# A change to a kernel

A Trainium2 kernel in raw Bass. Each change is traced through the code before it is run; then its result is given, and at the end why.

## The inputs

The reference program's inputs, by name, type and shape:

~~~text
dense_ctx: float32 [2048, 16]
ids: int32 [2048, 32]
tbl_0: float32 [125000, 16]
tbl_1: float32 [12500, 16]
tbl_2: float32 [1000, 16]
tbl_3: float32 [1250, 16]
tbl_4: float32 [12500, 16]
tbl_5: float32 [1000, 16]
tbl_6: float32 [1250, 16]
tbl_7: float32 [12500, 16]
tbl_8: float32 [1250, 16]
tbl_9: float32 [12500, 16]
tbl_10: float32 [1250, 16]
tbl_11: float32 [1250, 16]
tbl_12: float32 [1250, 16]
tbl_13: float32 [125000, 16]
tbl_14: float32 [1250, 16]
tbl_15: float32 [12500, 16]
tbl_16: float32 [12500, 16]
tbl_17: float32 [125000, 16]
tbl_18: float32 [12500, 16]
tbl_19: float32 [1250, 16]
tbl_20: float32 [1000, 16]
tbl_21: float32 [12500, 16]
tbl_22: float32 [1000, 16]
tbl_23: float32 [125000, 16]
tbl_24: float32 [12500, 16]
tbl_25: float32 [125000, 16]
tbl_26: float32 [12500, 16]
tbl_27: float32 [1250, 16]
tbl_28: float32 [12500, 16]
tbl_29: float32 [1000, 16]
tbl_30: float32 [125000, 16]
tbl_31: float32 [125000, 16]
W_top1: float32 [208, 512]
b_top1: float32 [512]
W_top2: float32 [512, 256]
b_top2: float32 [256]
W_top3: float32 [256, 1]
L0_rec_W0: float32 [32, 32, 64]
L0_rec_W1: float32 [32, 64, 64]
L0_rec_W2: float32 [32, 64, 64]
~~~

## The kernel

This version passes the check below. Parts that the changes do not touch are left out, as marked.

~~~python
import concourse.bass as bass
from concourse import mybir
from contextlib import ExitStack
F32 = mybir.dt.float32
I32 = mybir.dt.int32
ALU = mybir.AluOpType
ACT = mybir.ActivationFunctionType
AX = mybir.AxisListType
P = 128
B, M, D, H = 2048, 32, 16, 64
NLAYER = 3
TILES = B // P
STEPS = 2 * TILES
CH = 512
DC = CH // P
COLS = 2 * CH
QUAD = 32
FB = 8
WIN = 8
ROWS = P + FB
ROWS_DMAS = 5
DRAM_STEPS = 4
A_TILES = 4
B_TILES = WIN - A_TILES
GROUPS = ((0, 2), (2, 2))
NA, NB_ = 3, 2
POOL_TILES = {1: (0, 2), 2: (4, 4)}
POOL_SLOT = {1: 4, 2: 0}
SLOT_TILES = 2
NSLOT = 4
SLOTS = {0: (("c", 0, 2), ("c", 2, 2)),
         1: (("x", 0, 2), ("x", 2, 2), ("x", 4, 2), ("x", 6, 2), ("s", 2, 2), ("s", 4, 2), ("s", 6, 2)),
         2: (("x", 0, 2), ("x", 2, 2), ("x", 4, 2), ("x", 6, 2), ("s", 0, 2), ("s", 2, 2))}
X_SLOTS = 4
TURN_IN_FIRST = {1: (1, 2)}
TURN_SLOT = {2: 5, 4: 3, 6: 1}
TURN_IN_SECOND = {s: (s // 2 + 1, TURN_SLOT.get(s, 0)) for s in range(2, STEPS - 2, 2)}
AHEAD = 8
IDS = 4
F1, F2 = 512, 256
NB = B // CH
ORDER = [(0, 0), (0, 1)]
for _s in range(STEPS + 1):
    ORDER += [(1, _s)] if _s < STEPS else []
    ORDER += [(0, _s + 1)] if 1 <= _s < STEPS - 1 else []
    ORDER += [(2, _s - 1)] if _s >= 1 else []
RUN = {run: n for n, run in enumerate(ORDER)}
FIRST_SLOT = {run: sum(len(SLOTS[layer]) for layer, _ in ORDER[:n]) for n, run in enumerate(ORDER)}
def x_slots_end(layer, s):
    return FIRST_SLOT[layer, s] + X_SLOTS
def slots_end(layer, s):
    return FIRST_SLOT[layer, s] + len(SLOTS[layer])
def turned(s):
    return 1 + sum(at <= s for at in TURN_IN_FIRST) + sum(at < s for at in TURN_IN_SECOND)
def gathers_issued(s):
    return min(M * TILES, M // 2 * (s + 5) + min(AHEAD, max(0, 2 * (s - 3))))
def row_field(r):
    return r % FB + FB * (r // QUAD % (M // FB))
PARTNER_BLOCKS = tuple((g, lo, hi, shift) for g in range(P // QUAD)
                       for lo, hi, shift in ((0, g, 0), (g, P // QUAD, 1)) if lo < hi)
SINGLE_BLOCKS = tuple((g, i, i + 1, int(i >= g)) for g in range(P // QUAD) for i in range(QUAD // FB))
PATTERN_COPIES = 3 * (P // QUAD) - 1
SECOND_TILE_LEAD = 20
def partner_row(p):
    g, i, u = p // QUAD, p // FB % (QUAD // FB), p % FB
    return QUAD * i + FB + u - (i >= g)
def cin(nc, dense_t, ids, tables, w_top1, b_top1, w_top2, b_top2, w_top3, w0_pair, w0_swap,
        w0_own, w1, w2, rows_dram, z_dram, out):
    ctx = ExitStack()
    with ctx:
        def sb(name, shape, dt=F32):
            return ctx.enter_context(nc.sbuf_tensor(name, shape, dt))
        def ps(name, shape):
            return ctx.enter_context(nc.psum_tensor(name, shape, F32))
        def sem(name):
            return ctx.enter_context(nc.semaphore(name))
# ... lines 77 to 83 left out
        rep_b = [sb(f"rep_b{n}", [P, B_TILES, COLS]) for n in range(NB_)]
        slots = [sb(f"slot{n}", [P, 2, SLOT_TILES, CH]) for n in range(NSLOT)]
        pool_prod = {layer: sb(f"pool_prod{layer}", [P, 2, n, CH]) for layer, (_, n) in POOL_TILES.items()}
        x_sb = {layer: sb(f"x_sb{layer}", [P, 2, CH]) for layer in (1, 2)}
        s_sb = {layer: sb(f"s_sb{layer}", [P, 2, CH]) for layer in (1, 2)}
        relu01 = sb("relu01", [P, P, D])
        relu2 = sb("relu2", [P, P, D])
        z01 = sb("z01", [P, P])
        z2 = sb("z2", [P, P])
        w0_sb = sb("w0_sb", [P, A_TILES, H])
        w0_own_sb = sb("w0_own_sb", [M, H])
        w12_sb = [sb(f"w{n}_sb", [P, 2 * WIN, H]) for n in (1, 2)]
        b1_sb = sb("b1_sb", [P, F1 // P])
        b2_sb = sb("b2_sb", [P, F2 // P])
        wt3 = sb("wt3", [P, F2 // P])
        w0_swap_sb = relu2[:, :, :].rearrange("p b d -> p (b d)")[:, 0:A_TILES * H]\
            .rearrange("p (t k) -> p t k", k=H)
        flat = [rep_a[n][:, :, :].rearrange("p a b -> p (a b)") for n in range(NA)]
        z_all = flat[2][:, 0:2 * B].rearrange("p (l n) -> p l n", l=2)
        flat_b = rep_b[0][:, :, :].rearrange("p a b -> p (a b)")
        wt1 = [flat_b[:, F1 * n:F1 * (n + 1)] for n in range(2)]
        wt2 = flat_b[:, 2 * F1:2 * F1 + 4 * F2].rearrange("p (t n) -> p t n", t=F1 // P)
        h1 = [flat[n // 2][:, 2 * B // 2 * (n % 2):2 * B // 2 * (n % 2 + 1)].rearrange("p (t c) -> p t c", t=F1 // P)
              for n in range(NB)]
        h2 = [pool_prod[2][:, :, :, :].rearrange("p c t n -> p (c t) n")[:, 2 * n:2 * n + 2, :] for n in range(NB)]
        y_sb = x_sb[1][:, 0, :]
        acc = [ps(f"acc{n}", [P, CH]) for n in range(2)]
        x_ps = ps("x_ps", [P, 2, CH])
        s_ps = ps("s_ps", [P, 2, CH])
        tr = ps("tr", [P, 2, CH])
# ... lines 114 to 117 left out
        partner_e = [flat[2][:, (ROWS + P * h) * half_d:(ROWS + P * (h + 1)) * half_d] for h in range(2)]
        def halves(bank):
            return [bank[:, c, :] for c in range(2)]
        tile_banks = [halves(x_ps), [bank[:, :] for bank in acc]] * 2
        squares1 = relu2[0:M, :, :].rearrange("p b d -> p (b d)")[:, COLS:2 * COLS]\
            .rearrange("p (c n) -> p c n", c=2)
        squares_of = [squares1 if s == 1 else squares for s in range(STEPS)]
        mlp_banks = [bank[:, c, :] for bank in (tr, x_ps, s_ps) for c in range(2)]
        ids_in = [sem(f"ids_in{n}") for n in range(IDS)]
        weights_in = sem("weights_in")
        w0_in = sem("w0_in")
# ... lines 129 to 142 left out
        slot_full = sem("slot_full")
        slot_used = sem("slot_used")
        pool_full = {layer: sem(f"pool_full{layer}") for layer in (1, 2)}
        pool_used = {layer: sem(f"pool_used{layer}") for layer in (1, 2)}
# ... lines 147 to 151 left out
        relu2_kept = sem("relu2_kept")
        z01_summed = sem("z01_summed")
        z2_summed = sem("z2_summed")
        z01_stored = sem("z01_stored")
        z2_stored = sem("z2_stored")
        mlp_in = sem("mlp_in")
        wt2_in = sem("wt2_in")
        z_early_in = sem("z_early_in")
        z_late_in = sem("z_late_in")
        mlp_full = sem("mlp_full")
        mlp_out = sem("mlp_out")
        y_stored = sem("y_stored")
        block = ctx.enter_context(nc.Block())
        def rep_tiles(s, t, n):
            if t < A_TILES:
                return rep_a[s % NA][:, t:t + n, :].rearrange("p t (c n) -> p c t n", c=2)
            return rep_b[s % NB_][:, t - A_TILES:t - A_TILES + n, :].rearrange("p t (c n) -> p c t n", c=2)
        def partner_rows(s, lo, hi, shift):
            return bass.AP(tensor=rows_dram.tensor,
                           offset=(ROWS * (s % DRAM_STEPS) + QUAD * lo + FB - shift) * COLS,
                           ap=[[QUAD * COLS, hi - lo], [COLS, FB], [1, COLS]])
# ... lines 173 to 183 left out
        def _(sp):
            def load_ids(i):
                if i >= IDS:
                    sp.wait_ge(gathered[i % 2], 16 * M * ((i - IDS) // 2 + 1))
                sp.dma_start(ids_sb[:, i % IDS, :], ids[bass.ts(i, P), :]).then_inc(ids_in[i % IDS], 16)
            def store_rows(s):
                if s >= DRAM_STEPS:
                    at = s - DRAM_STEPS
                    if at >= 2:
                        sp.wait_ge(partner_in, partner_total[at])
                    for g in range(len(GROUPS)):
                        sp.wait_ge(rep_a_in[at % NA][g], 16 * (at // NA + 1))
                        sp.wait_ge(rep_b_in[at % NB_][g], 16 * (at // NB_ + 1))
                sp.wait_ge(x0t_ready, s // 2 + 1)
                of = x0t[:, s % 2, :, :]
                for n in range(QUAD // FB):
                    sp.dma_start(bass.AP(tensor=rows_dram.tensor,
                                         offset=(ROWS * (s % DRAM_STEPS) + FB * n) * COLS,
                                         ap=[[P, H], [QUAD * COLS, M // FB], [1, P]]), of).then_inc(rows_stored[s % 2], 16)
                sp.dma_start(bass.AP(tensor=rows_dram.tensor, offset=(ROWS * (s % DRAM_STEPS) + P) * COLS,
                                     ap=[[P, H], [1, P]]), of[:, 0, :]).then_inc(rows_stored[s % 2], 16)
            def windows(s, t, n):
                return bass.AP(tensor=rows_dram.tensor, offset=(ROWS * (s % DRAM_STEPS) + t) * COLS,
                               ap=[[COLS, P], [COLS, n], [1, COLS]])
            def load_a(s, g):
                t, n = GROUPS[g]
                if s == 2:
                    sp.wait_ge(partner_shown, 2)
                elif s >= NA:
                    sp.wait_ge(slot_full, x_slots_end(2, s - NA) + g + 1)
                sp.dma_start(rep_a[s % NA][:, t:t + n, :], windows(s, t, n)).then_inc(rep_a_in[s % NA][g], 16)
            def load_b(s):
                for g, (t, n) in enumerate(GROUPS):
                    sp.dma_start(rep_b[s % NB_][:, t:t + n, :], windows(s, A_TILES + t, n))\
                        .then_inc(rep_b_in[s % NB_][g], 16)
            def load_partner(s):
                sp.wait_ge(rows_stored[s % 2], 16 * ROWS_DMAS * (s // 2 + 1))
                if s > 2:
                    sp.wait_ge(partner_shown, s)
                    sp.wait_ge(squared, s)
                for g, lo, hi, shift in SINGLE_BLOCKS:
                    sp.dma_start(partner[QUAD * g + FB * lo:QUAD * g + FB * hi, :, :]
                                 .rearrange("p c n -> p (c n)"), partner_rows(s, lo, hi, shift))\
                        .then_inc(partner_in, 16)
            def turned_rows(i, ahead_of_b=None):
                store_rows(2 * i)
                if ahead_of_b is not None:
                    sp.wait_ge(slot_full, x_slots_end(2, ahead_of_b - 2))
                    sp.wait_ge(pool_full[2], ahead_of_b - 1)
                    load_b(ahead_of_b)
                sp.wait_ge(rows_stored[0], 16 * ROWS_DMAS * (i + 1))
                if ahead_of_b is not None:
                    load_partner(2 * i)
                for g in range(len(GROUPS)):
                    load_a(2 * i, g)
                if ahead_of_b is None:
                    load_partner(2 * i)
                store_rows(2 * i + 1)
            def store_z01(i):
                sp.wait_ge(z01_summed, i + 1)
                sp.dma_start(z_dram[0, :, bass.ts(i, P)], z01[:, :]).then_inc(z01_stored, 16)
            def store_z2(j):
                sp.wait_ge(z2_summed, j + 1)
                for half in range(2):
                    sp.dma_start(z_dram[1, 0:H, bass.ts(2 * j + half, P)], z2[H * half:H * half + H, :])\
                        .then_inc(z2_stored, 16)
            for i in range(IDS):
                load_ids(i)
            sp.dma_start(w0_sb[:, :, :], w0_pair).then_inc(w0_in, 16)
            sp.dma_start(w0_swap_sb, w0_swap).then_inc(w0_in, 16)
            sp.dma_start(w0_own_sb[:, :], w0_own).then_inc(w0_in, 16)
            for n, w in enumerate((w1, w2)):
                sp.dma_start(w12_sb[n][:, :, :], w).then_inc(weights_in, 16)
            sp.dma_start(b1_sb[:, :], b_top1.rearrange("(t p) -> p t", p=P),
                         allow_slow_non_contiguous=True).then_inc(weights_in, 16)
            sp.dma_start(b2_sb[:, :], b_top2.rearrange("(t p) -> p t", p=P),
                         allow_slow_non_contiguous=True).then_inc(weights_in, 16)
            sp.dma_start(wt3[:, :], w_top3.rearrange("(t p) o -> p (t o)", p=P),
                         allow_slow_non_contiguous=True).then_inc(weights_in, 16)
            store_rows(1)
            store_rows(0)
# ... lines 265 to 270 left out
            for s in range(1, STEPS - 1):
                if s in TURN_IN_FIRST:
                    turned_rows(TURN_IN_FIRST[s][0])
                if s % 2 == 1 and s + 2 < STEPS:
                    load_partner(s + 2)
                if s % 2 == 0:
                    store_z01(s // 2 - 1)
                if s % 4 == 1 and s >= 5:
                    store_z2((s - 5) // 4)
                if TURN_IN_SECOND.get(s, (0, 1))[1] == 0:
                    turned_rows(TURN_IN_SECOND[s][0], s + 1)
                else:
                    sp.wait_ge(slot_full, x_slots_end(2, s - 1))
                    sp.wait_ge(pool_full[2], s)
                    load_b(s + 1)
# ... lines 286 to 289 left out
                        load_a(s + 2, g)
                if s % 2 == 1 and s // 2 + IDS < TILES:
                    load_ids(s // 2 + IDS)
            sp.wait_ge(slot_full, slots_end(2, STEPS - 3))
            sp.dma_start(z_all[H:H + D, 1, :], dense_t).then_inc(mlp_in, 16)
            early = 3 * CH
            sp.wait_ge(z01_stored, 16 * early // P)
            sp.wait_ge(z2_stored, 16 * early // P)
            sp.dma_start(z_all[:, 0, 0:early], z_dram[0, :, 0:early]).then_inc(z_early_in, 16)
            sp.dma_start(z_all[0:H, 1, 0:early], z_dram[1, 0:H, 0:early]).then_inc(z_early_in, 16)
            sp.wait_ge(slot_full, x_slots_end(2, STEPS - 2))
            sp.wait_ge(pool_full[2], STEPS - 1)
            sp.dma_start(wt1[0], w_top1[0:2 * H, :]).then_inc(mlp_in, 16)
            sp.dma_start(wt1[1][0:H + D, :], w_top1[2 * H:, :]).then_inc(mlp_in, 16)
            sp.dma_start(wt2, w_top2.rearrange("(t p) n -> p t n", p=P)).then_inc(wt2_in, 16)
            store_z01(TILES - 1)
            sp.wait_ge(z01_stored, 16 * TILES)
            sp.dma_start(z_all[:, 0, early:], z_dram[0, :, early:]).then_inc(z_late_in, 16)
            store_z2(TILES // 2 - 1)
            sp.wait_ge(z2_stored, 16 * TILES)
            sp.dma_start(z_all[0:H, 1, early:], z_dram[1, 0:H, early:]).then_inc(z_late_in, 16)
            sp.wait_ge(mlp_out, NB * (F1 // P + F2 // P) + 1)
            sp.dma_start(out.rearrange("(n c) o -> n (c o)", c=CH), y_sb[0:P:P // NB, :]).then_inc(y_stored, 16)
            sp.wait_ge(y_stored, 16)
        @block.gpsimd
        def _(pool):
            def gather(i, ms):
                pool.wait_ge(ids_in[i % IDS], 16 * (i // IDS + 1))
                if i >= 2:
                    pool.wait_ge(transposed, i - 1)
                if i == 2:
                    pool.wait_ge(rows_spread, M // FB + 1)
                    for h in range(2):
                        pool.wait_ge(partner_spread[h], PATTERN_COPIES)
                for m in ms:
                    nc.gpsimd.indirect_dma_start(
                        emb[i % 2][:, m, :], None, tables[m][:, :],
                        bass.IndirectOffsetOnAxis(ap=ids_sb[:, i % IDS, m:m + 1], axis=0),
                    ).then_inc(gathered[i % 2], 16)
            def gathers(lo, hi):
                for i in range(lo // M, (hi + M - 1) // M):
                    gather(i, range(max(lo - M * i, 0), min(hi - M * i, M)))
            def products(layer, s):
                t, n = POOL_TILES[layer]
                if layer == 1:
                    pool.wait_ge(rep_a_in[s % NA][0], 16 * (s // NA + 1))
                else:
                    for g in range(len(GROUPS)):
                        pool.wait_ge(rep_b_in[s % NB_][g], 16 * (s // NB_ + 1))
                pool.wait_ge(s_kept[layer], s + 1)
                if s > 0:
                    pool.wait_ge(pool_used[layer], s)
                nc.gpsimd.tensor_tensor(
                    pool_prod[layer][:, :, :, :],
                    s_sb[layer][:, :, :].unsqueeze(2).broadcast_to([P, 2, n, CH]),
                    rep_tiles(s, t, n), ALU.mult).then_inc(pool_full[layer], 1)
            nc.gpsimd.memset(ident[:, :], 0.0).then_inc(ident_made, 1)
            pool.wait_ge(ident_made, 1)
            nc.gpsimd.affine_select(out=ident[:, :], in_=ident[:, :], compare_op=ALU.not_equal, fill=1.0,
                                    base=0, pattern=[[-1, P]], channel_multiplier=1).then_inc(ident_made, 1)
            gather(0, range(M))
            gather(1, range(SECOND_TILE_LEAD))
            products(1, 0)
            gather(1, range(SECOND_TILE_LEAD, M))
            for s in range(STEPS):
                if s < 3:
                    products(1, s + 1)
                products(2, s)
                if s >= 3 and s + 1 < STEPS:
                    products(1, s + 1)
                gathers(gathers_issued(s - 1), gathers_issued(s))
        @block.vector
        def _(dve):
            def product(layer, s, k):
                n = FIRST_SLOT[layer, s] + k
                of, t, width = SLOTS[layer][k]
                if n >= NSLOT:
                    dve.wait_ge(slot_used, n - NSLOT + 1)
                if of == "c":
                    dve.wait_ge(partner_shown, s + 1)
                    if s < 2:
                        dve.wait_ge(squared, s + 1)
                    dve.wait_ge(rep_a_in[s % NA][k], 16 * (s // NA + 1))
                    x = partner_ps[s]
                elif of == "x":
                    if layer == 1 and t >= A_TILES:
                        dve.wait_ge(rep_b_in[s % NB_][(t - A_TILES) // 2], 16 * (s // NB_ + 1))
                    dve.wait_ge(x_ready[layer], s + 1)
                    x = x_ps
                else:
                    dve.wait_ge(s_ready[layer], s + 1)
                    x = s_ps
                nc.vector.tensor_tensor(slots[n % NSLOT][:, :, 0:width, :],
                                        x[:, :, :].unsqueeze(2).broadcast_to([P, 2, width, CH]),
                                        rep_tiles(s, t, width), ALU.mult).then_inc(slot_full, 1)
            def sum01(i):
                dve.wait_ge(relu01_kept[0], 2 * i + 2)
                dve.wait_ge(relu01_kept[1], 2 * i + 2)
                if i > 0:
                    dve.wait_ge(z01_stored, 16 * i)
                nc.vector.tensor_reduce(z01[:, :], relu01[:, :, :], AX.X, ALU.add).then_inc(z01_summed, 1)
            def sum2(j):
                dve.wait_ge(relu2_kept, 4 * j + 4)
                if j > 0:
                    dve.wait_ge(z2_stored, 32 * j)
                nc.vector.tensor_reduce(z2[:, :], relu2[:, :, :], AX.X, ALU.add).then_inc(z2_summed, 1)
            dve.wait_ge(gathered[0], 16 * M)
            evens = emb[0][:, :, 0:D:2]
            by_row = rows_e.rearrange("p (r e) -> p r e", e=half_d)
            for n in range(QUAD // FB):
                nc.vector.tensor_copy(by_row[:, 0:P, :].rearrange("p (j n u) e -> p j n u e", n=QUAD // FB, u=FB)
                                      [:, :, n, :, :],
                                      evens.rearrange("p (j u) e -> p j u e", u=FB)).then_inc(rows_spread, 1)
            nc.vector.tensor_copy(by_row[:, P:ROWS, :], evens[:, 0:FB, :]).then_inc(rows_spread, 1)
            spread_partner(nc.vector.tensor_copy, 1, range(P // QUAD))
            dve.wait_ge(w0_in, 16 * 3)
            nc.vector.tensor_tensor(w0_sb[:, :, :], w0_sb[:, :, :], w0_swap_sb, ALU.add).then_inc(w0_summed, 1)
            for s in range(2):
                for k in range(len(SLOTS[0])):
# ... lines 409 to 428 left out
        def _(pe):
            def transpose(i, after):
                pe.wait_ge(gathered[i % 2], 16 * M * (i // 2 + 1))
                if i > 0:
                    pe.wait_ge(slot_full, slots_end(0, after))
                of = emb[i % 2][:, :, :].rearrange("p m d -> p (m d)")
                for j in range(M // FB):
                    for half in range(2):
                        last = nc.tensor.transpose(tr[0:H, half, P * j:P * (j + 1)],
                                                   of[:, P * j + half:P * (j + 1):2], ident[:, :])
                last.then_inc(transposed, 1)
            def turn_rows(of, at, banks):
                for k in range(half_d):
                    last = nc.tensor.transpose(banks[k // DC][:, P * (k % DC):P * (k % DC + 1)],
                                               of[:, at * half_d + k:(at + P - 1) * half_d + k + 1:half_d], ident[:, :])
                return last
            def pair_tile(bank, weight, moving, start, stop):
                for c in range(2):
                    last = nc.tensor.matmul(bank[H * c:H * c + H, :], weight, moving[:, c, :],
                                            start=start, stop=stop)
                return last
            def take_bank(layer, s):
                n = RUN[layer, s]
                if n >= 2:
                    earlier, at = ORDER[n - 2]
                    if earlier < 2:
                        pe.wait_ge(x_kept[earlier + 1], at + 1)
                    else:
                        pe.wait_ge(relu2_kept, at + 1)
                return acc[n % 2]
            def layer_of(layer, s, turn=(None, None), after=0):
                bank = take_bank(layer, s)
                weights = w12_sb[layer - 1] if layer else w0_sb
                first = True
                if layer == 0:
                    pe.wait_ge(squared, s + 1)
                    pair_tile(bank, w0_own_sb[:, :], squares_of[s], True, False)
                    first = False
                for k, (of, t, width) in enumerate(SLOTS[layer]):
                    if k == turn[1]:
                        transpose(turn[0], after)
                    if layer and k == POOL_SLOT[layer]:
                        tp, n = POOL_TILES[layer]
                        pe.wait_ge(pool_full[layer], s + 1)
                        for j in range(n):
                            last = pair_tile(bank, weights[:, WIN + tp + j, :], pool_prod[layer][:, :, j, :],
                                             first, False)
                            first = False
                        last.then_inc(pool_used[layer], 1)
                    at = FIRST_SLOT[layer, s] + k
                    pe.wait_ge(slot_full, at + 1)
                    for j in range(width):
                        w = t + j + (WIN if of == "s" else 0)
                        last = pair_tile(bank, weights[:, w, :], slots[at % NSLOT][:, :, j, :], first,
                                         (k, j) == (len(SLOTS[layer]) - 1, width - 1))
                        first = False
                    last.then_inc(slot_used, 1)
            pe.wait_ge(ident_made, 2)
            transpose(0, 0)
            pe.wait_ge(rows_spread, M // FB + 1)
            for t in range(2):
                turn_rows(rows_e, t, tile_banks[t]).then_inc(tile_shown, 1)
            pe.wait_ge(partner_spread[0], PATTERN_COPIES)
            turn_rows(partner_e[0], 0, halves(s_ps)).then_inc(partner_shown, 1)
            for t in range(2, A_TILES):
                pe.wait_ge(rep_a_in[0][0], 8 * (t - 1))
                turn_rows(rows_e, t, tile_banks[t]).then_inc(tile_shown, 1)
            pe.wait_ge(partner_spread[1], PATTERN_COPIES)
            pe.wait_ge(x0t_ready, 1)
            turn_rows(partner_e[1], 0, halves(tr)).then_inc(partner_shown, 1)
            pe.wait_ge(rep_a_in[0][1], 16)
            pe.wait_ge(w0_summed, 1)
            layer_of(0, 0)
            layer_of(0, 1)
            pe.wait_ge(weights_in, 16 * 5)
            for s in range(STEPS + 1):
                if s < STEPS:
                    layer_of(1, s, TURN_IN_FIRST.get(s, (None, None)), s)
                if 1 <= s < STEPS - 1:
                    layer_of(0, s + 1)
                if s >= 1:
                    layer_of(2, s - 1, TURN_IN_SECOND.get(s, (None, None)), s + 1)
            pe.wait_ge(mlp_in, 16 * 3)
            pe.wait_ge(z_early_in, 32)
            u = 0
            nbank = len(mlp_banks)
            for n in range(NB):
                cols = slice(CH * n, CH * (n + 1))
                if n == NB - 1:
                    pe.wait_ge(z_late_in, 32)
                for t in range(F1 // P):
                    if u >= nbank:
                        pe.wait_ge(mlp_out, u - nbank + 1)
                    nc.tensor.matmul(mlp_banks[u % nbank], wt1[0][:, P * t:P * (t + 1)], z_all[:, 0, cols],
                                     start=True, stop=False)
                    nc.tensor.matmul(mlp_banks[u % nbank], wt1[1][0:H + D, P * t:P * (t + 1)],
                                     z_all[0:H + D, 1, cols], start=False, stop=True).then_inc(mlp_full, 1)
                    u += 1
            pe.wait_ge(wt2_in, 16)
            for n in range(NB):
                for t in range(F2 // P):
                    pe.wait_ge(mlp_out, max(u - nbank + 1, (n + 1) * (F1 // P)))
                    for q in range(F1 // P):
                        last = nc.tensor.matmul(mlp_banks[u % nbank], wt2[:, q, P * t:P * (t + 1)], h1[n][:, q, :],
                                                start=(q == 0), stop=(q == F1 // P - 1))
                    last.then_inc(mlp_full, 1)
                    u += 1
            pe.wait_ge(mlp_out, u)
            for q in range(F2 // P):
                for n in range(NB):
                    last = nc.tensor.matmul(mlp_banks[0][32 * n:32 * n + 1, :], wt3[:, q:q + 1],
                                            h2[n][:, q, :], start=(q == 0), stop=(q == F2 // P - 1))
            last.then_inc(mlp_full, 1)
        @block.scalar
        def _(act):
            def take_x0t(i):
                act.wait_ge(transposed, i + 1)
                if i > 0:
                    for half in range(2):
                        act.wait_ge(rows_stored[half], 16 * ROWS_DMAS * i)
                nc.scalar.activation(x0t[:, :, :, :].rearrange("p h j b -> p h (j b)"), tr[0:H, :, :], ACT.Copy)\
                    .then_inc(x0t_ready, 1)
            def keep_tile(t):
                act.wait_ge(tile_shown, t + 1)
                for c in range(2):
                    nc.scalar.activation(rep_a[0][:, t, CH * c:CH * (c + 1)], tile_banks[t][c],
                                         ACT.Copy).then_inc(rep_a_in[0][t // 2], 4)
            def show_partner(s):
                act.wait_ge(partner_in, partner_total[s])
                act.wait_ge(x0t_ready, turned(s - 1))
                act.wait_ge(slot_full, slots_end(0, s - 1))
                nc.scalar.activation(partner_ps[s][:, :, :], partner[:, :, :], ACT.Copy).then_inc(partner_shown, 1)
            def square(s):
                if s < 2:
                    act.wait_ge(partner_shown, s + 1)
                else:
                    act.wait_ge(partner_in, partner_total[s])
                if s >= 2:
                    act.wait_ge(slot_used, FIRST_SLOT[0, s - 1] + 1)
                if s == 1:
                    act.wait_ge(w0_summed, 1)
                nc.scalar.activation(squares_of[s], partner_ps[s][0:M, :, :] if s < 2 else partner[0:M, :, :],
                                     ACT.Square).then_inc(squared, 1)
            def keep_x(layer, s):
                act.wait_ge(slot_used, slots_end(layer - 1, s))
                if layer == 2:
                    act.wait_ge(pool_used[1], s + 1)
                if s > 0:
                    act.wait_ge(x_ready[layer], s)
                    act.wait_ge(s_kept[layer], s)
                    act.wait_ge(relu01_kept[layer - 1], s)
                bank = acc[RUN[layer - 1, s] % 2]
                for c in range(2):
                    for half in range(2):
                        last = nc.scalar.activation(x_sb[layer][H * half:H * half + H, c, :],
                                                    bank[H * c:H * c + H, :], ACT.Relu)
                last.then_inc(x_kept[layer], 1)
            def keep_s(layer, s):
                act.wait_ge(x_kept[layer], s + 1)
                if s > 0:
                    act.wait_ge(pool_full[layer], s)
                    act.wait_ge(s_ready[layer], s)
                for quad in range(P // QUAD):
                    of = QUAD * (quad ^ 1)
                    last = nc.scalar.activation(s_sb[layer][QUAD * quad:QUAD * (quad + 1), :, :],
                                                x_sb[layer][of:of + QUAD, :, :], ACT.Copy)
                last.then_inc(s_kept[layer], 1)
            def show_x(layer, s, after):
                act.wait_ge(x_kept[layer], s + 1)
                if after is not None:
                    act.wait_ge(slot_full, x_slots_end(*after))
                nc.scalar.activation(x_ps[:, :, :], x_sb[layer][:, :, :], ACT.Copy).then_inc(x_ready[layer], 1)
            def show_s(layer, s, after):
                act.wait_ge(s_kept[layer], s + 1)
                if after is not None:
                    act.wait_ge(slot_full, slots_end(*after))
                nc.scalar.activation(s_ps[:, :, :], s_sb[layer][:, :, :], ACT.Copy).then_inc(s_ready[layer], 1)
            def keep_relu01(layer, s):
                act.wait_ge(x_kept[layer + 1], s + 1)
                if layer == 0 and s % 2 == 0 and s > 0:
                    act.wait_ge(z01_summed, s // 2)
                d = 2 * (s % 2) * DC
                nc.scalar.activation(
                    relu01[H * layer:H * layer + H, :, d:d + 2 * DC].rearrange("k b d -> k d b"),
                    x_sb[layer + 1][0:H, :, :].rearrange("k c (d b) -> k (c d) b", d=DC), ACT.Copy)\
                    .then_inc(relu01_kept[layer], 1)
            def keep_relu2(s):
                half = s // 2 % 2
                act.wait_ge(slot_used, slots_end(2, s))
                if s % 4 == 0 and s > 0:
                    act.wait_ge(z2_summed, s // 4)
                elif s == 0:
                    act.wait_ge(w0_summed, 1)
                bank = acc[RUN[2, s] % 2]
                for c in range(2):
                    d = (2 * (s % 2) + c) * DC
                    last = nc.scalar.activation(
                        relu2[H * half:H * half + H, :, d:d + DC].rearrange("k b d -> k d b"),
                        bank[H * c:H * c + H, :].rearrange("k (d b) -> k d b", d=DC), ACT.Relu)
                last.then_inc(relu2_kept, 1)
            act.wait_ge(gathered[0], 16 * M)
            spread_partner(lambda to, of: nc.scalar.activation(to, of, ACT.Copy), 0, (0, 1))
# ... lines 631 to 651 left out
            for s in range(1, STEPS + 1):
# ... lines 653 to 661 left out
                if s < STEPS:
                    keep_x(2, s)
                    keep_s(2, s)
                if TURN_IN_SECOND.get(s, (0, 1))[1] == 0:
                    take_x0t(TURN_IN_SECOND[s][0])
                if s + 1 < STEPS:
                    keep_x(1, s + 1)
# ... lines 669 to 678 left out
                    keep_relu01(1, s)
                if s + 1 < STEPS:
                    show_s(1, s + 1, (2, s - 1))
            keep_relu2(STEPS - 1)
            act.wait_ge(weights_in, 16 * 5)
            act.wait_ge(pool_used[2], STEPS)
            u = 0
            for bias, hidden, width in ((b1_sb, h1, F1), (b2_sb, h2, F2)):
                for n in range(NB):
                    for t in range(width // P):
                        act.wait_ge(mlp_full, u + 1)
                        nc.scalar.activation(hidden[n][:, t, :], mlp_banks[u % len(mlp_banks)], ACT.Relu,
                                             bias=bias[:, t:t + 1]).then_inc(mlp_out, 1)
                        u += 1
            act.wait_ge(mlp_full, u + 1)
            for n in range(NB):
                last = nc.scalar.activation(y_sb[32 * n:32 * n + 1, :], mlp_banks[0][32 * n:32 * n + 1, :], ACT.Copy)
            last.then_inc(mlp_out, 1)
def kernel(**inputs):
    import numpy as np
    import concourse.bacc as bacc
# ... lines 700 to 704 left out
    first, both = {}, np.zeros((P, A_TILES, 2), np.int64)
# ... lines 706 to 714 left out
    of = np.concatenate([as_is, swapped], axis=1)
# ... lines 716 to 727 left out
    args = {k: nc.dram_tensor(f"in_{k}", a.shape, mb.dt.from_np(a.dtype), kind="ExternalInput").ap()
            for k, a in named.items()}
    rows_dram = nc.dram_tensor("rows_dram", (DRAM_STEPS, ROWS, COLS), mb.dt.float32, kind="Internal").ap()
    z_dram = nc.dram_tensor("z_dram", (2, P, B), mb.dt.float32, kind="Internal").ap()
    out = nc.dram_tensor("out_y", (B, 1), mb.dt.float32, kind="ExternalOutput").ap()
    cin(nc, args["dense_t"], args["ids"], [args[f"tbl_{n}"] for n in range(M)], args["W_top1"],
        args["b_top1"], args["W_top2"], args["b_top2"], args["W_top3"], args["w0_pair"], args["w0_swap"],
        args["w0_own"], args["W1"], args["W2"], rows_dram, z_dram, out)
    r = run_bass_kernel_spmd(nc, [{f"in_{k}": a for k, a in named.items()}], core_ids=[0])
    return r.results[0]["out_y"]
~~~

## The check

Each version is built for the chip and then run in the instruction-level simulator with its race detector on. The run must end, and the outputs must be finite and agree with the reference within bounds. A version can fail by a data race, a semaphore race, a deadlock, NaN or inf, wrong values, a read of memory that it has not written, or a refusal by the build. The simulator fills memory that was never written with NaN and refuses most reads of bytes that still belong to an earlier tile.

## Change 1, to the kernel above

~~~diff
--- before.py
+++ after.py
@@ -38,7 +38,10 @@
 AHEAD = 8
 IDS = 4
 F1, F2 = 512, 256
-NB = B // CH
+NC = 2 * P
+SUBS = B // NC
+MLP1 = {4 * n + 5: n for n in range(SUBS - 1)}
+MLP2 = {4 * n + 7: n for n in range(SUBS - 1)}
 ORDER = [(0, 0), (0, 1)]
 for _s in range(STEPS + 1):
     ORDER += [(1, _s)] if _s < STEPS else []
@@ -54,6 +57,10 @@
     return 1 + sum(at <= s for at in TURN_IN_FIRST) + sum(at < s for at in TURN_IN_SECOND)
 def gathers_issued(s):
     return min(M * TILES, M // 2 * (s + 5) + min(AHEAD, max(0, 2 * (s - 3))))
+def first_units(n):
+    return 7 * n - min(n, 1) + F1 // P
+def second_units(n):
+    return 7 * (n + 1) - 1
 def row_field(r):
     return r % FB + FB * (r // QUAD % (M // FB))
 PARTNER_BLOCKS = tuple((g, lo, hi, shift) for g in range(P // QUAD)
@@ -65,7 +72,7 @@
     g, i, u = p // QUAD, p // FB % (QUAD // FB), p % FB
     return QUAD * i + FB + u - (i >= g)
 def cin(nc, dense_t, ids, tables, w_top1, b_top1, w_top2, b_top2, w_top3, w0_pair, w0_swap,
-        w0_own, w1, w2, rows_dram, z_dram, out):
+        w0_own, w1, w2, rows_dram, out):
     ctx = ExitStack()
     with ctx:
         def sb(name, shape, dt=F32):
@@ -88,7 +95,11 @@
         s_sb = {layer: sb(f"s_sb{layer}", [P, 2, CH]) for layer in (1, 2)}
         relu01 = sb("relu01", [P, P, D])
         relu2 = sb("relu2", [P, P, D])
-        z01 = sb("z01", [P, P])
+        z_sub = sb("z_sub", [P, 2, NC])
+        h1 = sb("h1", [P, F1 // P, NC])
+        h2 = sb("h2", [P, F2 // P, NC])
+        y_sb = sb("y_sb", [1, NC])
+        wt_sb = sb("wt_sb", [P, 2 * F1])
         z2 = sb("z2", [P, P])
         w0_sb = sb("w0_sb", [P, A_TILES, H])
         w0_own_sb = sb("w0_own_sb", [M, H])
@@ -99,14 +110,9 @@
         w0_swap_sb = relu2[:, :, :].rearrange("p b d -> p (b d)")[:, 0:A_TILES * H]\
             .rearrange("p (t k) -> p t k", k=H)
         flat = [rep_a[n][:, :, :].rearrange("p a b -> p (a b)") for n in range(NA)]
-        z_all = flat[2][:, 0:2 * B].rearrange("p (l n) -> p l n", l=2)
-        flat_b = rep_b[0][:, :, :].rearrange("p a b -> p (a b)")
-        wt1 = [flat_b[:, F1 * n:F1 * (n + 1)] for n in range(2)]
-        wt2 = flat_b[:, 2 * F1:2 * F1 + 4 * F2].rearrange("p (t n) -> p t n", t=F1 // P)
-        h1 = [flat[n // 2][:, 2 * B // 2 * (n % 2):2 * B // 2 * (n % 2 + 1)].rearrange("p (t c) -> p t c", t=F1 // P)
-              for n in range(NB)]
-        h2 = [pool_prod[2][:, :, :, :].rearrange("p c t n -> p (c t) n")[:, 2 * n:2 * n + 2, :] for n in range(NB)]
-        y_sb = x_sb[1][:, 0, :]
+        wt1 = [wt_sb[:, F1 * n:F1 * (n + 1)] for n in range(2)]
+        wt2 = wt_sb[:, :].rearrange("p (t n) -> p t n", t=F1 // P)
+        wt2_last = rep_b[0][:, :, :].rearrange("p a b -> p (a b)")[:, 0:4 * F2].rearrange("p (t n) -> p t n", t=F1 // P)
         acc = [ps(f"acc{n}", [P, CH]) for n in range(2)]
         x_ps = ps("x_ps", [P, 2, CH])
         s_ps = ps("s_ps", [P, 2, CH])
@@ -122,7 +128,6 @@
         squares1 = relu2[0:M, :, :].rearrange("p b d -> p (b d)")[:, COLS:2 * COLS]\
             .rearrange("p (c n) -> p c n", c=2)
         squares_of = [squares1 if s == 1 else squares for s in range(STEPS)]
-        mlp_banks = [bank[:, c, :] for bank in (tr, x_ps, s_ps) for c in range(2)]
         ids_in = [sem(f"ids_in{n}") for n in range(IDS)]
         weights_in = sem("weights_in")
         w0_in = sem("w0_in")
@@ -152,12 +157,10 @@
         relu2_kept = sem("relu2_kept")
         z01_summed = sem("z01_summed")
         z2_summed = sem("z2_summed")
-        z01_stored = sem("z01_stored")
-        z2_stored = sem("z2_stored")
-        mlp_in = sem("mlp_in")
+        z2_moved = sem("z2_moved")
+        dense_in = sem("dense_in")
+        wt1_in = sem("wt1_in")
         wt2_in = sem("wt2_in")
-        z_early_in = sem("z_early_in")
-        z_late_in = sem("z_late_in")
         mlp_full = sem("mlp_full")
         mlp_out = sem("mlp_out")
         y_stored = sem("y_stored")
@@ -239,14 +242,18 @@
                 if ahead_of_b is None:
                     load_partner(2 * i)
                 store_rows(2 * i + 1)
-            def store_z01(i):
-                sp.wait_ge(z01_summed, i + 1)
-                sp.dma_start(z_dram[0, :, bass.ts(i, P)], z01[:, :]).then_inc(z01_stored, 16)
-            def store_z2(j):
-                sp.wait_ge(z2_summed, j + 1)
-                for half in range(2):
-                    sp.dma_start(z_dram[1, 0:H, bass.ts(2 * j + half, P)], z2[H * half:H * half + H, :])\
-                        .then_inc(z2_stored, 16)
+            def load_first_weights(n):
+                if n > 0:
+                    sp.wait_ge(mlp_full, second_units(n - 1))
+                sp.dma_start(z_sub[H:H + D, 1, :], dense_t[:, bass.ts(n, NC)]).then_inc(dense_in, 16)
+                sp.dma_start(wt1[0], w_top1[0:2 * H, :]).then_inc(wt1_in, 16)
+                sp.dma_start(wt1[1][0:H + D, :], w_top1[2 * H:, :]).then_inc(wt1_in, 16)
+            def load_second_weights(n):
+                sp.wait_ge(mlp_full, first_units(n))
+                sp.dma_start(wt2, w_top2.rearrange("(t p) n -> p t n", p=P)).then_inc(wt2_in, 16)
+            def store_y(n):
+                sp.wait_ge(mlp_out, second_units(n + 1) if n < SUBS - 1 else second_units(n) + 1)
+                sp.dma_start(out.rearrange("(n c) o -> n (c o)", c=NC)[n:n + 1, :], y_sb[:, :]).then_inc(y_stored, 16)
             for i in range(IDS):
                 load_ids(i)
             sp.dma_start(w0_sb[:, :, :], w0_pair).then_inc(w0_in, 16)
@@ -273,10 +280,12 @@
                     turned_rows(TURN_IN_FIRST[s][0])
                 if s % 2 == 1 and s + 2 < STEPS:
                     load_partner(s + 2)
-                if s % 2 == 0:
-                    store_z01(s // 2 - 1)
-                if s % 4 == 1 and s >= 5:
-                    store_z2((s - 5) // 4)
+                if s % 4 == 0:
+                    load_first_weights(s // 4 - 1)
+                    if s >= 12:
+                        store_y(s // 4 - 3)
+                elif s % 2 == 0 and s >= 6:
+                    load_second_weights((s - 6) // 4)
                 if TURN_IN_SECOND.get(s, (0, 1))[1] == 0:
                     turned_rows(TURN_IN_SECOND[s][0], s + 1)
                 else:
@@ -290,27 +299,13 @@
                         load_a(s + 2, g)
                 if s % 2 == 1 and s // 2 + IDS < TILES:
                     load_ids(s // 2 + IDS)
-            sp.wait_ge(slot_full, slots_end(2, STEPS - 3))
-            sp.dma_start(z_all[H:H + D, 1, :], dense_t).then_inc(mlp_in, 16)
-            early = 3 * CH
-            sp.wait_ge(z01_stored, 16 * early // P)
-            sp.wait_ge(z2_stored, 16 * early // P)
-            sp.dma_start(z_all[:, 0, 0:early], z_dram[0, :, 0:early]).then_inc(z_early_in, 16)
-            sp.dma_start(z_all[0:H, 1, 0:early], z_dram[1, 0:H, 0:early]).then_inc(z_early_in, 16)
             sp.wait_ge(slot_full, x_slots_end(2, STEPS - 2))
             sp.wait_ge(pool_full[2], STEPS - 1)
-            sp.dma_start(wt1[0], w_top1[0:2 * H, :]).then_inc(mlp_in, 16)
-            sp.dma_start(wt1[1][0:H + D, :], w_top1[2 * H:, :]).then_inc(mlp_in, 16)
-            sp.dma_start(wt2, w_top2.rearrange("(t p) n -> p t n", p=P)).then_inc(wt2_in, 16)
-            store_z01(TILES - 1)
-            sp.wait_ge(z01_stored, 16 * TILES)
-            sp.dma_start(z_all[:, 0, early:], z_dram[0, :, early:]).then_inc(z_late_in, 16)
-            store_z2(TILES // 2 - 1)
-            sp.wait_ge(z2_stored, 16 * TILES)
-            sp.dma_start(z_all[0:H, 1, early:], z_dram[1, 0:H, early:]).then_inc(z_late_in, 16)
-            sp.wait_ge(mlp_out, NB * (F1 // P + F2 // P) + 1)
-            sp.dma_start(out.rearrange("(n c) o -> n (c o)", c=CH), y_sb[0:P:P // NB, :]).then_inc(y_stored, 16)
-            sp.wait_ge(y_stored, 16)
+            sp.dma_start(wt2_last, w_top2.rearrange("(t p) n -> p t n", p=P)).then_inc(wt2_in, 16)
+            load_first_weights(SUBS - 1)
+            for n in range(SUBS - 3, SUBS):
+                store_y(n)
+            sp.wait_ge(y_stored, 16 * SUBS)
         @block.gpsimd
         def _(pool):
             def gather(i, ms):
@@ -385,13 +380,13 @@
             def sum01(i):
                 dve.wait_ge(relu01_kept[0], 2 * i + 2)
                 dve.wait_ge(relu01_kept[1], 2 * i + 2)
-                if i > 0:
-                    dve.wait_ge(z01_stored, 16 * i)
-                nc.vector.tensor_reduce(z01[:, :], relu01[:, :, :], AX.X, ALU.add).then_inc(z01_summed, 1)
+                if i >= 2:
+                    dve.wait_ge(mlp_full, first_units(i // 2 - 1))
+                nc.vector.tensor_reduce(z_sub[:, 0, bass.ts(i % 2, P)], relu01[:, :, :], AX.X, ALU.add).then_inc(z01_summed, 1)
             def sum2(j):
                 dve.wait_ge(relu2_kept, 4 * j + 4)
                 if j > 0:
-                    dve.wait_ge(z2_stored, 32 * j)
+                    dve.wait_ge(z2_moved, 2 * j)
                 nc.vector.tensor_reduce(z2[:, :], relu2[:, :, :], AX.X, ALU.add).then_inc(z2_summed, 1)
             dve.wait_ge(gathered[0], 16 * M)
             evens = emb[0][:, :, 0:D:2]
@@ -456,6 +451,32 @@
                     else:
                         pe.wait_ge(relu2_kept, at + 1)
                 return acc[n % 2]
+            def first_hidden(n, c):
+                if c == 0:
+                    pe.wait_ge(z01_summed, 2 * n + 2)
+                    pe.wait_ge(z2_moved, 2 * n + 2)
+                    pe.wait_ge(dense_in, 16 * (n + 1))
+                    pe.wait_ge(wt1_in, 32 * (n + 1))
+                for half in range(2):
+                    of = P * (2 * c + half)
+                    bank = tr[:, c, bass.ts(half, NC)]
+                    nc.tensor.matmul(bank, wt1[0][:, of:of + P], z_sub[:, 0, :], start=True, stop=False)
+                    nc.tensor.matmul(bank, wt1[1][0:H + D, of:of + P], z_sub[0:H + D, 1, :], start=False, stop=True)\
+                        .then_inc(mlp_full, 1)
+            def second_hidden(n, c):
+                pe.wait_ge(mlp_out, first_units(n))
+                pe.wait_ge(wt2_in, 16 * (n + 1))
+                of = wt2_last if n == SUBS - 1 else wt2
+                for q in range(F1 // P):
+                    last = nc.tensor.matmul(tr[:, c, 0:NC], of[:, q, P * c:P * (c + 1)], h1[:, q, :],
+                                            start=(q == 0), stop=(q == F1 // P - 1))
+                last.then_inc(mlp_full, 1)
+            def to_y(n):
+                pe.wait_ge(mlp_out, second_units(n))
+                for q in range(F2 // P):
+                    last = nc.tensor.matmul(tr[0:1, 1, NC:2 * NC], wt3[:, q:q + 1], h2[:, q, :],
+                                            start=(q == 0), stop=(q == F2 // P - 1))
+                last.then_inc(mlp_full, 1)
             def layer_of(layer, s, turn=(None, None), after=0):
                 bank = take_bank(layer, s)
                 weights = w12_sb[layer - 1] if layer else w0_sb
@@ -465,6 +486,15 @@
                     pair_tile(bank, w0_own_sb[:, :], squares_of[s], True, False)
                     first = False
                 for k, (of, t, width) in enumerate(SLOTS[layer]):
+                    if layer == 2 and k in (1, 3):
+                        if after - 1 in MLP1:
+                            pe.wait_ge(slot_full, slots_end(0, min(after, STEPS - 1)))
+                            first_hidden(MLP1[after - 1], k // 2)
+                        elif after - 1 in MLP2:
+                            pe.wait_ge(slot_full, slots_end(0, min(after, STEPS - 1)))
+                            if k == 1 and MLP2[after - 1] > 0:
+                                to_y(MLP2[after - 1] - 1)
+                            second_hidden(MLP2[after - 1], k // 2)
                     if k == turn[1]:
                         transpose(turn[0], after)
                     if layer and k == POOL_SLOT[layer]:
@@ -508,37 +538,14 @@
                     layer_of(0, s + 1)
                 if s >= 1:
                     layer_of(2, s - 1, TURN_IN_SECOND.get(s, (None, None)), s + 1)
-            pe.wait_ge(mlp_in, 16 * 3)
-            pe.wait_ge(z_early_in, 32)
-            u = 0
-            nbank = len(mlp_banks)
-            for n in range(NB):
-                cols = slice(CH * n, CH * (n + 1))
-                if n == NB - 1:
-                    pe.wait_ge(z_late_in, 32)
-                for t in range(F1 // P):
-                    if u >= nbank:
-                        pe.wait_ge(mlp_out, u - nbank + 1)
-                    nc.tensor.matmul(mlp_banks[u % nbank], wt1[0][:, P * t:P * (t + 1)], z_all[:, 0, cols],
-                                     start=True, stop=False)
-                    nc.tensor.matmul(mlp_banks[u % nbank], wt1[1][0:H + D, P * t:P * (t + 1)],
-                                     z_all[0:H + D, 1, cols], start=False, stop=True).then_inc(mlp_full, 1)
-                    u += 1
-            pe.wait_ge(wt2_in, 16)
-            for n in range(NB):
-                for t in range(F2 // P):
-                    pe.wait_ge(mlp_out, max(u - nbank + 1, (n + 1) * (F1 // P)))
-                    for q in range(F1 // P):
-                        last = nc.tensor.matmul(mlp_banks[u % nbank], wt2[:, q, P * t:P * (t + 1)], h1[n][:, q, :],
-                                                start=(q == 0), stop=(q == F1 // P - 1))
-                    last.then_inc(mlp_full, 1)
-                    u += 1
-            pe.wait_ge(mlp_out, u)
-            for q in range(F2 // P):
-                for n in range(NB):
-                    last = nc.tensor.matmul(mlp_banks[0][32 * n:32 * n + 1, :], wt3[:, q:q + 1],
-                                            h2[n][:, q, :], start=(q == 0), stop=(q == F2 // P - 1))
-            last.then_inc(mlp_full, 1)
+            last_sub = SUBS - 1
+            for c in range(2):
+                first_hidden(last_sub, c)
+            pe.wait_ge(mlp_out, first_units(last_sub))
+            to_y(last_sub - 1)
+            for c in range(2):
+                second_hidden(last_sub, c)
+            to_y(last_sub)
         @block.scalar
         def _(act):
             def take_x0t(i):
@@ -557,6 +564,10 @@
                 act.wait_ge(partner_in, partner_total[s])
                 act.wait_ge(x0t_ready, turned(s - 1))
                 act.wait_ge(slot_full, slots_end(0, s - 1))
+                if s - 2 in MLP1:
+                    act.wait_ge(mlp_out, first_units(MLP1[s - 2]))
+                elif s - 2 in MLP2:
+                    act.wait_ge(mlp_out, second_units(MLP2[s - 2]))
                 nc.scalar.activation(partner_ps[s][:, :, :], partner[:, :, :], ACT.Copy).then_inc(partner_shown, 1)
             def square(s):
                 if s < 2:
@@ -612,6 +623,30 @@
                     relu01[H * layer:H * layer + H, :, d:d + 2 * DC].rearrange("k b d -> k d b"),
                     x_sb[layer + 1][0:H, :, :].rearrange("k c (d b) -> k (c d) b", d=DC), ACT.Copy)\
                     .then_inc(relu01_kept[layer], 1)
+            def move_z2(n):
+                act.wait_ge(z2_summed, n + 1)
+                if n > 0:
+                    act.wait_ge(mlp_full, first_units(n - 1))
+                for half in range(2):
+                    nc.scalar.activation(z_sub[0:H, 1, bass.ts(half, P)], z2[H * half:H * half + H, :], ACT.Copy)\
+                        .then_inc(z2_moved, 1)
+            def keep_h1(n):
+                act.wait_ge(mlp_full, first_units(n))
+                for t in range(F1 // P):
+                    nc.scalar.activation(h1[:, t, :], tr[:, t // 2, bass.ts(t % 2, NC)], ACT.Relu,
+                                         bias=b1_sb[:, t:t + 1]).then_inc(mlp_out, 1)
+            def keep_y(units):
+                act.wait_ge(mlp_full, units)
+                if units > second_units(1):
+                    act.wait_ge(y_stored, 16 * (units // 7 - 1))
+                nc.scalar.activation(y_sb[:, :], tr[0:1, 1, NC:2 * NC], ACT.Copy).then_inc(mlp_out, 1)
+            def keep_h2(n):
+                act.wait_ge(mlp_full, second_units(n))
+                if n > 0:
+                    keep_y(second_units(n))
+                for t in range(F2 // P):
+                    nc.scalar.activation(h2[:, t, :], tr[:, t, 0:NC], ACT.Relu, bias=b2_sb[:, t:t + 1])\
+                        .then_inc(mlp_out, 1)
             def keep_relu2(s):
                 half = s // 2 % 2
                 act.wait_ge(slot_used, slots_end(2, s))
@@ -662,6 +697,8 @@
                 if s < STEPS:
                     keep_x(2, s)
                     keep_s(2, s)
+                if s in MLP1:
+                    move_z2(MLP1[s])
                 if TURN_IN_SECOND.get(s, (0, 1))[1] == 0:
                     take_x0t(TURN_IN_SECOND[s][0])
                 if s + 1 < STEPS:
@@ -679,21 +716,17 @@
                     keep_relu01(1, s)
                 if s + 1 < STEPS:
                     show_s(1, s + 1, (2, s - 1))
+                if s == min(MLP1):
+                    act.wait_ge(weights_in, 16 * 5)
+                if s in MLP1:
+                    keep_h1(MLP1[s])
+                elif s in MLP2:
+                    keep_h2(MLP2[s])
             keep_relu2(STEPS - 1)
-            act.wait_ge(weights_in, 16 * 5)
-            act.wait_ge(pool_used[2], STEPS)
-            u = 0
-            for bias, hidden, width in ((b1_sb, h1, F1), (b2_sb, h2, F2)):
-                for n in range(NB):
-                    for t in range(width // P):
-                        act.wait_ge(mlp_full, u + 1)
-                        nc.scalar.activation(hidden[n][:, t, :], mlp_banks[u % len(mlp_banks)], ACT.Relu,
-                                             bias=bias[:, t:t + 1]).then_inc(mlp_out, 1)
-                        u += 1
-            act.wait_ge(mlp_full, u + 1)
-            for n in range(NB):
-                last = nc.scalar.activation(y_sb[32 * n:32 * n + 1, :], mlp_banks[0][32 * n:32 * n + 1, :], ACT.Copy)
-            last.then_inc(mlp_out, 1)
+            move_z2(SUBS - 1)
+            keep_h1(SUBS - 1)
+            keep_h2(SUBS - 1)
+            keep_y(second_units(SUBS - 1) + 1)
 def kernel(**inputs):
     import numpy as np
     import concourse.bacc as bacc
@@ -728,10 +761,9 @@
     args = {k: nc.dram_tensor(f"in_{k}", a.shape, mb.dt.from_np(a.dtype), kind="ExternalInput").ap()
             for k, a in named.items()}
     rows_dram = nc.dram_tensor("rows_dram", (DRAM_STEPS, ROWS, COLS), mb.dt.float32, kind="Internal").ap()
-    z_dram = nc.dram_tensor("z_dram", (2, P, B), mb.dt.float32, kind="Internal").ap()
     out = nc.dram_tensor("out_y", (B, 1), mb.dt.float32, kind="ExternalOutput").ap()
     cin(nc, args["dense_t"], args["ids"], [args[f"tbl_{n}"] for n in range(M)], args["W_top1"],
         args["b_top1"], args["W_top2"], args["b_top2"], args["W_top3"], args["w0_pair"], args["w0_swap"],
-        args["w0_own"], args["W1"], args["W2"], rows_dram, z_dram, out)
+        args["w0_own"], args["W1"], args["W2"], rows_dram, out)
     r = run_bass_kernel_spmd(nc, [{f"in_{k}": a for k, a in named.items()}], core_ids=[0])
     return r.results[0]["out_y"]
~~~

### Trace

1. The hunks in diff order:
   - Constants: `NC = 256`, `SUBS = 8`, `MLP1 = {5:0, 9:1, ..., 29:6}` and `MLP2 = {7:0, ..., 31:6}`, plus `first_units` and `second_units`.
   - Signature: `z_dram` goes.
   - Buffers: `z01` becomes `z_sub`. `h1`, `h2`, `y_sb` and `wt_sb` get their own space. `wt1` and `wt2` share `wt_sb`, and `wt2_last` lies over `rep_b[0]`.
   - PSUM: `mlp_banks` goes and the MLP uses the two banks of `tr`.
   - Semaphores: `z2_moved`, `dense_in` and `wt1_in` are new.
   - SP: z stores become weight loads and y stores, and the tail is rewritten.
   - DVE: the waits of `sum01` and `sum2` change.
   - PE: `first_hidden`, `second_hidden` and `to_y` run before slots 1 and 3 of layer 2, and a new tail follows.
   - ACT: `show_partner` gains waits. `move_z2`, `keep_h1`, `keep_h2` and `keep_y` are added.
   - Host: `z_dram` is dropped.

2. Unit counts. PE increments `mlp_full` to 4 (`first_hidden(0)`), 6 (`second_hidden(0)`), 10 (`first_hidden(1)`), 11 (`to_y(0)`), 13 (`second_hidden(1)`) and 17. The formulas give `first_units` = 4, 10, 17 and `second_units` = 6, 13, 20. For n=7 they give 53 and 55, with the last `to_y` at 56. ACT raises `mlp_out` by 4, 2, 4, then 1+2, reaching the same numbers.

3. Does `to_y(0)` at s=11 overwrite `tr[0:1, 1, 256:512]` before `keep_h1(1)` has read it? Its own wait is only `mlp_out` >= 6. Before it stands `pe.wait_ge(slot_full, slots_end(0, 12))`. The products of (0,11) and (0,12) wait for `partner_shown`, and `show_partner(11)` waits `mlp_out` >= `first_units(1)` = 10. The read is therefore finished. In the tail, the explicit wait for `first_units(7)` does this.

4. Other users of `tr`. The transposes of the second kind run at even s from 2 to 28, and the MLP runs at odd s. At s=5, PE waits for the products of (0,6). The next `show_partner(7)` waits `mlp_out` >= 4, and the transpose at s=6 waits `slots_end(0, 7)`, which follows that show. `keep_h1` and `keep_h2` read only after all units of their stage, so these reads and PE's writes of that stage are not in one bank together. Groups in a bank run one after another: a later `start=True` clears bits but not finished data. The position of `show_partner` in the ACT loop is left out; at the start of the iteration before its product its new wait is already reachable.

5. z operands. `first_hidden(n, 0)` waits for `z01_summed` 2n+2, `z2_moved` 2n+2, dense and weights. `sum01(2)` waits `mlp_full` >= 4 before it overwrites columns 0:128, and `sum01(4)` waits for 10. `move_z2(1)` waits for 4, and `sum2(j)` waits `z2_moved` >= 2j before replacing `z2`. All 80 read rows of `z_sub[:, 1]` are written: 0:64 by ACT and 64:80 by DMA.

6. Can PE stop at slot 1 waiting for `z2_moved` while others need it? At s=5, ACT calls `move_z2(0)` before `keep_x(1, 6)`, and `show_s(1, 6, (2, 4))` follows later. DVE can fill up to slot 4 of (2,4) while PE stands there. The place of `sum2` in the DVE loop is left out, so no cycle is shown by the printed lines.

7. Reuse of `wt_sb`. `load_second_weights(n)` waits until `first_hidden(n)` is complete. `load_first_weights(n)` waits for `second_units(n-1)`. At SP s=8 that is 6, from PE s=7, whose operands SP issued earlier. `wt1_in` and `dense_in` for n are thus issued only after PE passed the waits for n-1. The same holds for `wt2_in` through n=6: load n waits for `first_units(n)`, which follows `second_hidden(n-1)`.

8. y. `keep_h2(2)` has units 20, so it waits `y_stored` >= 16 before writing y(1). At 55 it waits for 96 and at 56 for 112, matching six and seven earlier stores. `store_y(0)` at s=12 waits `mlp_out` >= 13, after y(0). The tail issues 5, 6 and 7, making 128 in all. Each store is complete before the next y is written, so increments of two stores do not mix.

9. `wt2_last` bytes. `rep_b[0]` last holds step 30. Layer 2 reads it through x slots and Pool products; its s slots use tiles 0 to 3, in `rep_a`. The waits `x_slots_end(2, 30)` and `pool_full[2]` >= 31 cover both, so the memory is free.

10. `wt2_last` semaphore. Load 6 is issued at SP s=30, after `mlp_full` >= `first_units(6)`, as the seventh increment of 16: `wt2_in` goes from 96 to 112. After the loop SP issues `wt2_last` with `.then_inc(wt2_in, 16)`, going to 128. Its reader waits 128, but `second_hidden(6, 0)` at PE s=31 waits `wt2_in` >= 112. Does anything put PE's 112 wait, or load 6's completion, ahead of the eighth DMA? Between the two DMAs SP waits for `slot_full` and `pool_full[2]` only, never for `wt2_in`.

11. Test with slot numbers. `x_slots_end(2, 30)` needs product k=3 of (2,30). With `NSLOT = 4` that product needs `slot_used` = FIRST+0, which is F+4-4+... for n=F+3: n-4+1 = F, meaning the slots before (2,30) are used. So PE need not even have consumed slot 0 of (2,30), and the MLP hook sits before slot 1. `pool_full[2]` >= 31 is the product of step 30 itself and requires only earlier use, `pool_used[2]` >= 30. Neither implies that PE passed the 112 wait.

12. Hence PE need not have passed its 112 wait when `wt2_last` is issued. The Trainium skill on DMA says that each transfer's engines add their own increments, that completion is not FIFO for one issuing engine, and that two DMAs in flight sharing a semaphore can let an intermediate wait pass before the first landed. The sum 112 could be met by some increments of each if both were in flight. The consequence would then be `wt2` read partly as old `wt1` bytes.

13. Space. New buffers add 2048+4096+2048+1024+4096 bytes and remove 512, so about 12.5 KiB net per partition. Allocations in lines 77 to 83 are left out, so the total cannot be formed. New operands are legal: outputs to PSUM are fp32, at most 256 columns within one bank, and the new ACT partition starts are 0 and 64.

14. Weighing. Counts, bank handovers and buffer reuse close. The open place is `wt2_in`: SP has no wait for it between the last two loads, and the 112 wait stands unordered with the eighth transfer. It is structural, so a detector of semaphore order should meet it on any schedule. The premature read is its consequence and only possible. The forecast is a semaphore race near step 31.

Verdict before the run: it fails with a semaphore race (chance of passing: 17 in 100).

### Result

The version passed the check.

## Why change 1 passed

A near version failed with a data race:

~~~text
PsumBankConflict: PSUM bank conflict (core 0): Activation READ(tr) and the earlier PE WRITE(tr) both use PSUM bank 7, partitions 0-31, and nothing orders them: the earlier instruction is PE instruction #2678 and engine Activation is only synchronized with PE instructions through #2676.
Prior Instruction I-8389 :  PE Matmult out=[dt.float32@tr_set+768:[[1024, 1], [1, 256]]] in=[dt.float32@h2_set+256:[[512, 128], [1, 256]], dt.float32@wt3_set+1:[[2, 128], [1, 1]]] start_tensor_calc=False stop_tensor_calc=True tile_size=(128, 32) tile_position=(0, 0)  update:S[mlp_full]++1
[cut]
~~~

From that version to this one:

~~~diff
--- before.py
+++ after.py
@@ -488,7 +488,5 @@
                 for k, (of, t, width) in enumerate(SLOTS[layer]):
                     if layer == 2 and k in (1, 3):
-                        if after == 0:
-                            pass
-                        elif after - 1 in MLP1:
+                        if after - 1 in MLP1:
                             pe.wait_ge(slot_full, slots_end(0, min(after, STEPS - 1)))
                             first_hidden(MLP1[after - 1], k // 2)
@@ -544,4 +542,5 @@
             for c in range(2):
                 first_hidden(last_sub, c)
+            pe.wait_ge(mlp_out, first_units(last_sub))
             to_y(last_sub - 1)
             for c in range(2):
~~~

The pass most easily breaks at the end of PE's stream. `first_hidden(7, c)` fills both banks of `tr`, and `keep_h1(7)` reads them. `to_y(6)` then writes `tr[0:1, 1, NC:2 * NC]`, inside the region that holds the last 128 rows of that hidden layer.

`to_y(6)` itself waits only for `mlp_out` >= `second_units(6)` = 48, which says nothing about `keep_h1(7)`. The tail line `pe.wait_ge(mlp_out, first_units(last_sub))` asks for 52, which all four of its activations have to supply.

The near version lacks that line. Its message names PE's write at `tr_set+768` with `h2_set+256` and `wt3_set+1`, the second matmul of `to_y`. Activation is synchronized only through #2676, two instructions before #2678. That fits `keep_h1(7)`, which waits for `mlp_full` 52, before both matmuls of `to_y(6)`. The message does not name the exact activation; `keep_h1(7)` is likely.

The rule comes from the message, and the Trainium skill's PSUM page agrees: two engines in one bank and quadrant must be ordered. Inside the loop, `show_partner` waits for `first_units` and PE's `slot_full` wait carries that over. The tail has no such chain. The other hunk removes a branch that never runs, since layer 2 gets `after` of at least 2.

The trace in hindsight. Step 14 went wrong: "a detector of semaphore order should meet it on any schedule". Steps 10 to 12 show that nothing printed puts PE's wait for `wt2_in` 112 before the eighth DMA. That stands. What was assumed is that the checker calls this a semaphore race. Both DMAs come from SP, which alone does not order their increments; the run shows only that the checker raised nothing.

By the Trainium skill's DMA page, completion is not FIFO per issuing engine.

Step 3 had the line that decides the case. Step 14 should have ranked it as the riskiest access.

Step 4's claim about `tr` left out one handover: `first_hidden(7)` after `keep_h2(6)`. It is closed by `pe.wait_ge(z2_moved, 2 * n + 2)` with 16, because `move_z2(7)` follows `keep_h2(6)` on ACT. Step 11's formula is garbled, though its result F is right. Step 2 has a wrong number: `first_units(7)` is 7 * 7 - 1 + 4 = 52, not 53.

To carry over. When work interleaved in a loop also gets a tail, check each PSUM handover again there, since waits carried by the loop's other instructions are gone. A wait for only part of the increments of two transfers in flight on one DMA semaphore is a chip hazard by the DMA page.
